# A change to a kernel

A Trainium2 kernel in raw Bass. Each change is traced through the code before it is run; then its result is given, and at the end why.

## The inputs

From the reference program:

~~~python
kernel_name = 'mk_flamingo_gated_d1_seqx_r2_4541a5'
~~~

The reference program's inputs, by name, type and shape:

~~~text
x: float32 [32, 224, 512]
ctx_768: float32 [32, 750, 384]
mask_BxS_bk0: bool [32, 224]
g_xattn: float32 [1]
g_ffn: float32 [1]
L0_xattn_Wq: float32 [512, 512]
L0_xattn_Wkv: float32 [1024, 384]
L0_ffn_w1: float32 [2048, 512]
L0_ffn_b1: float32 [2048]
L0_ffn_w2: float32 [512, 2048]
L0_ffn_b2: float32 [512]
~~~

## The kernel

This version passes the check below. Parts that the changes do not touch are left out, as marked.

~~~python
from contextlib import ExitStack
import concourse.bass as bass
from concourse import mybir
F32, F32R = mybir.dt.float32, mybir.dt.float32r
BF16 = mybir.dt.bfloat16
I32, U8 = mybir.dt.int32, mybir.dt.uint8
I8 = mybir.dt.int8
ALU = mybir.AluOpType
ACT = mybir.ActivationFunctionType
AX = mybir.AxisListType
LN_EPS = 1e-5
RMS_EPS = 1e-5
# ... lines 13 to 15 left out
def gated_cross_attention_bit_ffn(nc, x, ctx_t, mask_row, mask_col, g_xattn, g_ffn,
                                  wq_t, wkv_t, w1_t, b1, w2_t, b2, out):
    B, S, D = x.shape
    C, M = ctx_t.shape[1], ctx_t.shape[2]
    F = w1_t.shape[1]
# ... lines 21 to 23 left out
    DC, CC, FC = D // 128, C // 128, F // 128
    NBLK = 4
# ... lines 26 to 32 left out
    MJ = 6
    MC = M // MJ
    MH = MJ // 2
# ... lines 36 to 46 left out
    assert 2 * DC == QTR and DC * F == FC * D and QTR % 2 == 0 and HPG == 4 and NG == 4 and CC == 3
# ... lines 48 to 50 left out
    with outer:
        def sem(name):
            return outer.enter_context(nc.semaphore(name))
# ... lines 54 to 85 left out
        wq_s = sb("wq_s", [128, DC, D])
        wkv_h, wkv_l = sb("wkv_h", [128, CC, 2 * D], F32R), sb("wkv_l", [128, CC, 2 * D], F32R)
        y = sb("y", [128, CC, M])
        y_h, y_l = sb("y_h", [128, 2, CC, M], F32R), sb("y_l", [128, 2, CC, M], F32R)
# ... lines 90 to 103 left out
        room = held(DC * D) + 2 * held(CC * 2 * D) + held(CC * M) + 2 * held(2 * CC * M)
# ... lines 105 to 150 left out
        wq_raw = stage[:, at:at + DC * D].rearrange("p (c n) -> p c n", c=DC)
        at += DC * D
        wkv_raw = stage[:, at:at + CC * 2 * D].rearrange("p (c n) -> p c n", c=CC)
        ps_score = [banks[:, 2 * BANK * e:2 * BANK * e + M] for e in range(2)]
        ps_pt = [[psum[0:MC, 2 * e + hf, 0:MH * RP] for hf in range(2)] for e in range(2)]
# ... lines 156 to 176 left out
        EARLY = 2
# ... lines 178 to 181 left out
        class Flow:
            def __init__(self, name):
                self.y, self.yh, self.yl, self.yfree = (sem(f"{name}_y"), sem(f"{name}_yh"), sem(f"{name}_yl"),
                                                        sem(f"{name}_yfree"))
                self.k, self.kh, self.kl = sem(f"{name}_k"), sem(f"{name}_kh"), sem(f"{name}_kl")
                self.v, self.va, self.vd = sem(f"{name}_v"), sem(f"{name}_va"), sem(f"{name}_vd")
                self.ld, self.st = [sem(f"{name}_ld{h}") for h in range(2)], [sem(f"{name}_st{h}") for h in range(2)]
                self.x1, self.mom, self.xc = sem(f"{name}_x1"), sem(f"{name}_mom"), sem(f"{name}_xc")
                self.x1b, self.max, self.out = sem(f"{name}_x1b"), sem(f"{name}_max"), sem(f"{name}_out")
            def primed(self):
                return (self.k, self.kh, self.kl, self.v, self.va, self.vd, self.yh, self.yl, self.y, self.yfree, *self.st)
        main, aside = Flow("a"), Flow("s")
        a_mask, a_gin = sem("a_mask"), sem("a_gin")
        a_wq, a_wk, a_wv, a_w = sem("a_wq"), sem("a_wk"), sem("a_wv"), sem("a_w")
# ... lines 196 to 202 stand in the diff
        a_b2 = sem("a_b2")
        own_f = sem("own_f")
        own_ident, own_var, own_dve, own_w = sem("own_ident"), sem("own_var"), sem("own_dve"), sem("own_w")
        s_zero, s_done = sem("s_zero"), sem("s_done")
        c_st, c_end = sem("c_st"), [sem(f"c_end{i}") for i in range(2)]
        met_pe, met_pool, met_sp, met_slow = sem("met_pe"), sem("met_pool"), sem("met_sp"), sem("met_slow")
        class Path:
            def __init__(self, slot):
                self.slot = slot
                self.buf = (xa, xs)[slot]
                self.x, self.st = sem(f"p{slot}_x"), sem(f"p{slot}_st")
                self.mv, self.rstd, self.xn = sem(f"p{slot}_mv"), sem(f"p{slot}_rstd"), sem(f"p{slot}_xn")
                self.xt, self.xe = sem(f"p{slot}_xt"), sem(f"p{slot}_xe")
                self.q, self.qh, self.ql = sem(f"p{slot}_q"), sem(f"p{slot}_qh"), sem(f"p{slot}_ql")
                self.s, self.max, self.exp = sem(f"p{slot}_s"), sem(f"p{slot}_max"), sem(f"p{slot}_exp")
                self.pt, self.pa, self.pd = sem(f"p{slot}_pt"), sem(f"p{slot}_pa"), sem(f"p{slot}_pd")
                self.o, self.oe = sem(f"p{slot}_o"), sem(f"p{slot}_oe")
                self.rows, self.on = sem(f"p{slot}_rows"), sem(f"p{slot}_on")
# ... lines 221 to 223 left out
        last, rest = Path(0), Path(1)
        ONE = 1
        primed = (*main.primed(), *last.primed(), a_w, a_wuse, a_wsum, a_wmm, a_wmean, c_st, *aside.primed(), *rest.primed())
        RB = NBLK - 1
        class Slow:
# ... lines 229 to 234 left out
            def each(self, end, first, work, finish):
                with self.eng.If(self.eng.snap(self.most) > 1):
                    first()
                    with self.eng.Fori(0, end) as b:
                        f = self.eng.value_load(kind[0:1, bass.ds(b, 1)])
                        with self.eng.If(f > 1):
                            work(b, self.eng.snap(self.n))
                            self.eng.reg_add(self.n, self.n, 1)
                        with self.eng.Else():
                            self.eng.sem_inc(met_slow, 1)
                    finish(self.eng.snap(self.n))
                with self.eng.Else():
                    self.eng.sem_inc(met_slow, 1)
# ... lines 248 to 276 left out
        b_bias, b_b1 = sem("b_bias"), sem("b_b1")
        b_xq, b_x1 = [sem(f"b_xq{i}") for i in range(4)], [sem(f"b_x1{i}") for i in range(RING)]
        b_st = [sem(f"b_st{i}") for i in range(2)]
        t_xt, t_xe, t_h, t_he = sem("t_xt"), sem("t_xe"), sem("t_h"), sem("t_he")
        t_g, t_ss, t_hr, t_max, t_hs = sem("t_g"), sem("t_ss"), sem("t_hr"), sem("t_max"), sem("t_hs")
        t_hq, t_ht, t_hp = sem("t_hq"), sem("t_ht"), sem("t_hp")
        t_hd, t_hl = sem("t_hd"), sem("t_hl")
        t_y, t_ye, t_yo = sem("t_y"), sem("t_ye"), sem("t_yo")
        own_ms, own_h = sem("own_ms"), sem("own_h")
        def exists(k):
            return not isinstance(k, int) or 0 <= k < NT
        def is_step(s, n):
            return isinstance(s, int) and s == n
        def is_end(k):
            return isinstance(k, int) and k >= NT - LAG
        def is_early(s):
            return isinstance(s, int) and s < EARLY
        def run_steps(eng, step, first, end):
            for s in range(first, RING):
                step(s, s, 0)
            with eng.Fori(1, NT // RING - 1) as u:
                for j in range(RING):
                    step(eng.snap(u * RING + j), j, u)
            for s in range(NT - RING, end):
                step(s, s % RING, s // RING)
# ... lines 302 to 345 left out
            pool.wait_ge(own_f, 4)
            pool.tensor_scalar(f_q[:, h, :], f_c[:, h, :], -ROUND, 1.0, ALU.add, ALU.mult).then_inc(out_done, 1)
            pool.sem_clear(own_f)
        with nc.Block() as block:
            @block.sync
            def _(sp):
                wkv_in = wkv_t.rearrange("(c p) n -> p c n", p=128)
                sp.dma_start(y[:], ctx_t[0].rearrange("(c p) m -> p c m", p=128)).then_inc(a_y, 16)
                sp.dma_start(wkv_raw[:, :, D:2 * D], wkv_in[:, :, D:2 * D]).then_inc(a_wv, 16)
                sp.dma_start(wkv_raw[:, :, 0:D], wkv_in[:, :, 0:D]).then_inc(a_wk, 16)
# ... lines 356 to 364 stand in the diff
                        sp.wait_ge(a_yl, CC * (b + 2) + ONE)
                        sp.sem_inc(met_sp, 1)
                        sp.dma_start(y[:], ctx_t[bass.ds(b + 2, 1)].rearrange("a (c p) m -> p (a c) m", p=128)).then_inc(a_y, 16)
                    if j == 1 and more_pairs(t, 2):
                        sp.wait_ge(last.xt, t + 2 + ONE)
                        sp.sem_inc(met_sp, 1)
                        load_pair(2 * t + 4)
                def results(b):
                    sp.wait_ge(last.on, b + 1 + ONE)
                    sp.sem_inc(met_sp, 1)
                    sp.dma_start(rows(attn_d, b, RB), attn[0:R, :]).then_inc(last.st, 16)
                    sp.dma_start(vmean_d[bass.ds(b, 1), :], attn[R:RM, :]).then_inc(last.st, 16)
                def ffn_load(q, b, whole, f=main, w=0):
# ... lines 378 to 380 left out
                    for h in range(2):
# ... lines 382 to 389 left out
                        else:
# ... lines 391 to 394 left out
                            sp.dma_start(f_c[R:PT, 1, :], rows(attn_d, b, RB)).then_inc(f.ld[1], 16)
# ... lines 396 to 415 left out
                def slow(b, n):
                    sp.wait_ge(aside.yl, CC * n + ONE)
# ... lines 418 to 431 left out
                def slow_first():
                    sp.wait_ge(a_yl, CC + ONE)
                    sp.wait_ge(s_zero, 1)
                def slow_finish(n):
# ... lines 436 to 440 left out
                slow_sp.each(B, slow_first, slow, slow_finish)
                def step(s, j, u):
                    k = s + 2
                    if exists(k):
                        for i in range(2):
                            if is_step(k, ENDS[i]):
                                for h in range(2):
                                    sp.wait_ge(main.st[h], 32 * (B - 1 + i) + ONE)
                                copy_one(B - 2 + i, c_end[i])
                        slot, n = ring_at(j, u, -2, 4)
                        if exists(k - 4):
                            sp.wait_ge(t_xt, k - 4 + 1)
                            sp.sem_inc(met_sp, 1)
                        sp.dma_start(xq[:, slot, :], xq_d[bass.ds(k * 128, 128), :]).then_inc(b_xq[slot], 16)
                        slot, n = ring_at(j, u, -2, RING)
                        if exists(k - RING):
                            sp.wait_ge(t_yo, k - RING + 1)
                            sp.sem_inc(met_sp, 1)
                        sp.dma_start(x1[:, slot, :], x1_d[bass.ds(k * 128, 128), :]).then_inc(b_x1[slot], 16)
                    if is_step(s, 2):
                        stored(B - 1)
                        ffn_load(B - 1, B - 1, False, main, 1)
                    if is_step(s, NT - RING):
                        ffn_store(B - 2, B - 2)
                    if is_step(s, ENDS[0] - 2):
                        ffn_store(B - 1, B - 1, main, x1_d, xq_d, 1)
                    k = s - LAG - 2
                    if exists(k):
                        sp.wait_ge(t_yo, k + 1)
                        sp.sem_inc(met_sp, 1)
                        sp.dma_start(out_flat[bass.ds(k * 128, 128), :], yo[:, (j - LAG - 2) % 2, :]).then_inc(b_st[(j - LAG - 2) % 2], 16)
                def copies(b, done):
                    sp.dma_start(rows(x1_d, b, 0, NBLK), rows(x1_s, b, 0, NBLK)).then_inc(done, 16)
                    sp.dma_start(rows(xq_d, b, 0, NBLK), rows(xq_s, b, 0, NBLK)).then_inc(done, 16)
# ... lines 475 to 480 left out
                def copy_one(b, done):
                    with sp.If(sp.snap(slow_sp.most) > 1):
                        f = sp.value_load(kind[0:1, b:b + 1])
                        with sp.If(f > 1):
                            copies(b, done)
                            sp.wait_ge(done, 32)
# ... lines 487 to 521 left out
                copier.each(B - 2, copies_first, lambda b, n: copies(b, c_st), copies_finish)
# ... lines 523 to 525 left out
                sp.wait_ge(a_yl, CC * B + ONE)
                step(-2, -2, 0)
                sp.dma_start(b1_row[:], one_row(b1).to_broadcast([128, F])).then_inc(b_bias, 16)
                w2_piece(B - 1, B // 8 - 1, 1)
                step(-1, -1, 0)
                step(0, 0, 0)
                step(1, 1, 0)
# ... lines 533 to 535 left out
                run_steps(sp, step, 2, NT + LAG + 2)
# ... lines 537 to 539 left out
            def _(pool):
# ... lines 541 to 550 left out
                def split_y(b, slot, f=main):
                    for c in range(CC):
                        pool.wait_ge(f.yh, CC * b + c + 1 + ONE)
# ... lines 554 to 615 left out
                def step(s, j, u):
                    k = s - 1
                    if exists(k):
                        c = cols[:, (j - 1) % RING, :]
                        pool.wait_ge(t_ss, k + 1)
                        pool.sem_inc(met_pool, 1)
                        pool.tensor_scalar(c[:, HMS:HMS + 1], c[:, HSS:HSS + 1], 1.0 / F, RMS_EPS, ALU.mult, ALU.add).then_inc(own_ms, 1)
                        pool.wait_ge(own_ms, 1)
                        pool.tensor_tensor(c[:, HR:HR + 1], c[:, HMS:HMS + 1], half[:], ALU.pow).then_inc(t_hr, 1)
                        pool.sem_clear(own_ms)
                    k = s - LAG - 1
                    if exists(k) and not is_end(k):
                        at_, slot = (j - LAG - 1) % 2, (j - LAG - 1) % RING
                        pool.wait_ge(t_ye, k + 1)
                        pool.sem_inc(met_pool, 1)
                        pool.tensor_tensor(yo[:, at_, :], yo[:, at_, :], x1[:, slot, 0:D], ALU.add).then_inc(t_yo, 1)
                    k = s - TURN
                    if exists(k) and not is_step(k, NT - 1):
                        for g in range(2):
                            pool.wait_ge(t_hp, 2 * k + g + 1)
                            if exists(k - 2):
                                pool.wait_ge(t_y, k - 1)
                            pool.sem_inc(met_pool, 1)
                            at_ = slice(FU * g, FU * g + FU)
                            pool.tensor_copy(chunks(hq_t[:, j % 2, at_]), by_chunk(hp_t[:, j % 2, FU // 4 * g:FU // 4 * g + FU // 4].bitcast(I8))).then_inc(t_hd, 1)
                    for h in range(2):
                        if is_step(s, 3 + h):
                            centred(B - 2, h)
                        if is_step(s, 5 + h):
                            rounded(B - 2, h)
                        if is_step(s, 6 + h):
                            centred(B - 1, h, main, 1)
                        if is_step(s, NT - RING + 1 + h):
                            rounded(B - 1, h, main, 1)
                    for h in range(2):
                        if is_step(s, 4):
                            summed(B - 1, h, main, 1)
                def final():
# ... lines 654 to 656 left out
                    step(1, 1, 0)
                def slow(b, n):
# ... lines 659 to 664 left out
                def slow_finish(n):
                    pool.wait_ge(s_done, 1)
                slow_pool = Slow(pool, "pool")
                slow_pool.each(B, lambda: None, slow, slow_finish)
                batches(pool, period, middle, final, 1)
                run_steps(pool, step, EARLY, NT + 1)
            @block.scalar
            def _(act):
                act.dma_start(mask_bytes, mask_row.rearrange("a (b s) -> (a b) s", s=S)).then_inc(a_mrow, 16)
                act.wait_ge(a_zero, 2)
                act.dma_start(xa[0:R, :], rows(x_flat, 0, RB)).then_inc(last.x, 16)
                act.dma_start(xa[RM:RM + R, :], rows(x_flat, 1, RB)).then_inc(last.x, 16)
                act.dma_start(mcol8[0:R, :], mask_col).then_inc(a_mask, 16)
                act.dma_start(mcol8[RM:RM + R, 0:(B - 1) * NBLK], mask_col[:, NBLK:]).then_inc(a_mask, 16)
                act.wait_ge(a_y, 16 + ONE)
                for c in range(CC):
                    act.activation(y_h[:, 0, c, :], y[:, c, :], ACT.Copy).then_inc(a_yh, 1)
                for i, arrived in ((1, a_wv), (0, a_wk)):
# ... lines 683 to 693 stand in the diff
                def heads(p, n):
                    act.wait_ge(p.q, n + 1 + ONE)
                    for s in range(2):
                        for e in range(2):
                            act.activation(q_h[:, s, :, e, :], ps_q[:, :, RM * s:RM * s + RM], ACT.Copy,
                                           scale=head_col[:, e:e + 1]).then_inc(p.qh, 1)
                def next_y(b, j, c):
                    act.wait_ge(a_y, 16 * (b + 3) + ONE)
                    act.wait_ge(a_yfree, b + 1 + ONE)
                    act.activation(y_h[:, j, c, :], y[:, c, :], ACT.Copy).then_inc(a_yh, 1)
                def k_half(m, par, g, hf, f=main):
                    s0, s1 = KH[hf]
                    act.wait_ge(f.k, 2 * NG * m + (2 * g + hf + 1) + ONE)
                    act.activation(k_h[:, g, s0:s1], ps_proj[k_bank[par][g, hf]][:, 0:s1 - s0], ACT.Copy).then_inc(f.kh, 1)
                def v_chunk(m, par, slot, i, f=main):
                    act.wait_ge(f.v, MJ * m + i + 1 + ONE)
                    act.activation(v[:, slot, i, :], ps_proj[v_bank[par][i]][0:MC], ACT.Copy).then_inc(f.va, 1)
# ... lines 711 to 715 left out
                def first_half(p, n1, g, e):
                    act.wait_ge(p.pt, n1 + (2 * (2 * g + e) + 1))
                    act.activation(prob_t[:, g % 2, e, 0:MH, :].rearrange("p j n -> p (j n)"), ps_pt[e][0],
                                   ACT.Copy).then_inc(p.pa, 1)
# ... lines 720 to 750 left out
                    first_half(last, n1, 3, 1)
                    k_half(m, 0, 3, 0)
                    k_half(m, 0, 3, 1)
                def odd(b, t, attends, projects):
                    n0, n1, m = b * NP + ONE, b * (2 * NP) + ONE, b + 1
                    if projects:
                        turned(last, t + 1)
                    if attends:
                        softmax(last, n0, 0, 0)
# ... lines 760 to 765 stand in the diff
                        first_half(last, n1, 0, 1)
                        softmax(last, n0, 1, 0)
                        softmax(last, n0, 1, 1)
                    if projects:
                        k_half(m, 1, 0, 1)
                        v_chunk(m, 1, 0, 2)
                    if attends:
                        first_half(last, n1, 1, 0)
                        first_half(last, n1, 1, 1)
                    if projects:
# ... lines 776 to 779 left out
                    if attends:
                        softmax(last, n0, 2, 0)
                    if projects:
                        k_half(m, 1, 1, 1)
                    if attends:
# ... lines 785 to 787 left out
                    if attends:
                        first_half(last, n1, 2, 0)
                        first_half(last, n1, 2, 1)
                    if projects:
                        v_chunk(m, 1, 0, 4)
                    if attends:
                        softmax(last, n0, 3, 0)
                        softmax(last, n0, 3, 1)
                    if projects:
                        k_half(m, 1, 2, 0)
                        heads(last, t + 1)
                    if attends:
                        first_half(last, n1, 3, 0)
                        first_half(last, n1, 3, 1)
                    if projects:
# ... lines 803 to 814 left out
                def integers(s, j):
                    k = s - 1
                    if exists(k):
                        h, c = (j - 1) % 2, cols[:, (j - 1) % RING, :]
                        act.wait_ge(t_hs, k + 1)
                        if exists(k - 2):
                            act.wait_ge(t_ht, 2 * (k - 2) + 2)
                        act.activation(hq[:, h, :], hid[:, h, :], ACT.Copy, scale=c[:, HS:HS + 1]).then_inc(t_hq, 1)
                def squares(s, j):
                    act.wait_ge(t_g, 2 * s + 2)
                    if exists(s - 1):
# ... lines 826 to 828 left out
                def step(s, j, u):
                    if exists(s):
                        gelu(s, j, 0)
                        gelu(s, j, 1)
                    if is_step(s, NT - 1):
                        squares(s, j)
                        integers(s, j)
                        integers(s + 1, j + 1)
                    elif exists(s):
                        integers(s, j)
                        squares(s, j)
                    k = s - LAG
                    if exists(k) and not is_end(k):
                        at_, c = (j - LAG) % 2, cols[:, (j - LAG) % RING, :]
                        act.wait_ge(t_y, k + 1)
                        if exists(k - 2):
                            at2, n = ring_at(j, u, LAG + 2, 2)
                            act.wait_ge(b_st[at2], 16 * n)
                        act.activation(yo[:, at_, :], ps_y, ACT.Copy, scale=c[:, HDEQ:HDEQ + 1]).then_inc(t_ye, 1)
# ... lines 848 to 864 left out
                def slow(b, n):
                    act.wait_ge(aside.y, 16 * (n + 1) + ONE)
                    act.wait_ge(aside.yfree, n + ONE)
                    for c in range(CC):
                        act.activation(y_h[:, 1, c, :], y[:, c, :], ACT.Copy).then_inc(aside.yh, 1)
# ... lines 870 to 879 left out
                    with act.Fori(0, NBLK) as k:
                        i = act.snap(n * NBLK + k)
                        n0, n1 = act.snap(i * NP + ONE), act.snap(i * (2 * NP) + ONE)
                        turned(rest, i)
                        heads(rest, i)
                        for g in range(NG):
                            for e in range(2):
                                softmax(rest, n0, g, e)
                            for e in range(2):
                                first_half(rest, n1, g, e)
# ... lines 890 to 896 stand in the diff
            def _(dve):
                dve.memset(mcol8[:], 0).then_inc(a_zero, 1)
                dve.memset(xa[:], 0.0).then_inc(a_zero, 1)
                dve.memset(w_sums[:], 0.0).then_inc(a_zero, 1)
                for i in range(HPG):
                    for e in range(2):
                        dve.memset(head_col[HD * i:HD * i + HD, e:e + 1], SCALE if i % 2 == e else 0.0).then_inc(a_head, 1)
                dve.wait_ge(a_mrow, 16)
                dve.tensor_reduce(live_b[:], mask_bytes.rearrange("b (k r) -> b k r", r=R), AX.X, ALU.max).then_inc(a_flag, 1)
                dve.wait_ge(a_flag, 1)
# ... lines 907 to 923 left out
                def normalise(p, n, col):
                    at_ = slice(col, col + 1) if isinstance(col, int) else bass.ds(col, 1)
                    dve.wait_ge(p.rstd, n + 1 + ONE)
                    dve.tensor_tensor(x_keep[:], x_rstd[:], mcol[:, at_], ALU.mult).then_inc(own_dve, 1)
                    dve.wait_ge(own_dve, 1)
                    dve.tensor_scalar(p.buf[:], p.buf[:], x_mv[:, 0:1], x_keep[:], ALU.subtract, ALU.mult).then_inc(p.xn, 1)
                    dve.sem_clear(own_dve)
# ... lines 931 to 949 left out
                def second_half(p, n1, g, e):
                    dve.wait_ge(p.pt, n1 + (2 * (2 * g + e) + 2))
                    dve.tensor_copy(prob_t[:, g % 2, e, MH:MJ, :].rearrange("p j n -> p (j n)"), ps_pt[e][1]).then_inc(p.pd, 1)
# ... lines 953 to 969 left out
                    ffn_moments(dve, h, own_dve, f.mom, w)
                def x1_peak(q, h, f=main, w=0):
                    dve.wait_ge(f.xc, 2 * q + h + 1)
                    ffn_peak(dve, h, f.max, w)
                def weights(b):
                    dve.wait_ge(a_w, 16 * (b + 1) + ONE)
                    dve.tensor_reduce(w_sums[:, bass.ds(b, 1)], w_part[:], AX.X, ALU.add,
                                      apply_absolute_value=True).then_inc(a_wuse, 1)
                moments(last, 0, 32 + ONE)
# ... lines 979 to 988 stand in the diff
                    dve.tensor_tensor(wkv_l[:, :, w], wkv_raw[:, :, w], wkv_h[:, :, w].bitcast(F32), ALU.subtract).then_inc(a_wlo, 1)
                def even(b, t, late):
                    n0, n1, m = b * NP + ONE, b * (2 * NP) + ONE, b + 1
                    ffn = not isinstance(b, int) or b >= 1
                    if more_pairs(t, 1):
                        moments(last, t + 1, 32 * (t + 2) + ONE)
                    negated_max(last, n0, 0, 0)
                    negated_max(last, n0, 0, 1)
                    if more_pairs(t, 1):
                        normalise(last, t + 1, (t + 1) * (2 * NBLK) + RB)
# ... lines 999 to 1037 left out
                def odd(b, t, late, attends, projects):
                    n0, n1, m = b * NP + ONE, b * (2 * NP) + ONE, b + 1
                    if attends:
                        negated_max(last, n0, 0, 0)
                        negated_max(last, n0, 0, 1)
                    if projects:
                        k_half(m, 1, 0, 0)
                    if attends:
                        second_half(last, n1, 0, 0)
                        second_half(last, n1, 0, 1)
                    if projects:
                        v_chunk(m, 1, 0, 1)
                    if attends:
                        negated_max(last, n0, 1, 0)
                        negated_max(last, n0, 1, 1)
                    if projects:
                        k_half(m, 1, 0, 1)
                    if attends:
# ... lines 1056 to 1058 left out
                    if projects:
                        k_half(m, 1, 1, 0)
                    if attends:
# ... lines 1062 to 1068 left out
                    if projects:
                        k_half(m, 1, 1, 1)
                        v_chunk(m, 1, 0, 3)
                    if attends:
# ... lines 1073 to 1078 left out
                    if projects:
                        k_half(m, 1, 2, 0)
                    if attends:
                        second_half(last, n1, 3, 0)
                        second_half(last, n1, 3, 1)
                    if projects:
                        heads(last, t + 1)
                        v_chunk(m, 1, 0, 5)
                    if attends:
                        heads_out(last, b, 2, 1)
                        heads_out(last, b, 3)
                    if projects:
                        k_half(m, 1, 2, 1)
                        k_half(m, 1, 3, 0)
                    if attends:
                        divided(last, b, 32 * b + ONE)
                    if projects:
# ... lines 1096 to 1117 left out
                def widened(s, j, u, i):
                    slot, n = ring_at(j, u, 0, RING)
                    if i == 0:
                        dve.wait_ge(b_x1[slot], 16 * n)
                        if exists(s - 2):
                            dve.wait_ge(t_hq, s - 1)
                    at_ = slice(FU * i, FU * i + FU)
                    dve.wait_ge(t_h, 2 * s + i + 1)
                    dve.scalar_tensor_tensor(out=hid[:, j % 2, at_], in0=ps_h_early if is_early(s) else ps_h[i],
                                             scalar=x1[:, slot, D:D + 1], in1=b1_row[:, at_],
                                             op0=ALU.mult, op1=ALU.add).then_inc(t_he, 1)
                def columns(s, j):
                    k = s - 1
                    if exists(k):
                        c = cols[:, (j - 1) % RING, :]
                        dve.wait_ge(t_hr, k + 1)
                        dve.wait_ge(t_max, k + 1)
                        dve.tensor_scalar(c[:, HCLIP:HCLIP + 1], c[:, HMAX:HMAX + 1], c[:, HR:HR + 1], CLIP,
                                          ALU.mult, ALU.max).then_inc(own_h, 1)
                        dve.wait_ge(own_h, 1)
                        dve.reciprocal(c[:, HINV:HINV + 1], c[:, HCLIP:HCLIP + 1]).then_inc(own_h, 1)
                        dve.tensor_scalar(c[:, HDEQ:HDEQ + 1], c[:, HCLIP:HCLIP + 1], y_out[:], 1.0, ALU.mult, ALU.mult).then_inc(own_h, 1)
                        dve.wait_ge(own_h, 3)
                        dve.tensor_scalar(c[:, HS:HS + 1], c[:, HINV:HINV + 1], LEVELS, c[:, HR:HR + 1],
                                          ALU.mult, ALU.mult).then_inc(t_hs, 1)
                        dve.sem_clear(own_h)
                def inputs(k, j):
                    dve.wait_ge(t_xt, k + 1)
                    dve.tensor_copy(chunks(xq_t[:, j % 2, :]), by_chunk(ps_xb_early if is_early(k - 1) else ps_xb)).then_inc(t_xe, 1)
                def peak(s, j):
                    dve.wait_ge(t_g, 2 * s + 2)
                    dve.tensor_reduce(cols[:, j % RING, HMAX:HMAX + 1], hid[:, j % 2, :], AX.X, ALU.max,
                                      apply_absolute_value=True).then_inc(t_max, 1)
                def finished(k):
                    at_, c = k % 2, cols[:, k % RING, :]
                    dve.wait_ge(t_y, k + 1)
                    dve.wait_ge(t_yo, k)
# ... lines 1155 to 1169 stand in the diff
                            dve.wait_ge(t_ht, 2 * k + g + 1)
                            if is_step(k, NT - 1):
                                dve.wait_ge(t_y, k - 1)
                                dve.tensor_copy(chunks(hq_t[:, j % 2, FU * g:FU * g + FU]), by_chunk(ps_hb[g])).then_inc(t_hl, 1)
                                continue
# ... lines 1175 to 1180 stand in the diff
                        peak(s, j)
                    if isinstance(s, int) and s >= NT:
                        finished(NT - LAG + s - NT)
                    for h in range(2):
                        if is_step(s, 2 + h):
                            x1_moments(B - 2, h)
                        if is_step(s, 4 + h):
                            x1_peak(B - 2, h)
                        if is_step(s, 5 + h):
                            x1_moments(B - 1, h, main, 1)
                        if is_step(s, NT - RING + h):
                            x1_peak(B - 1, h, main, 1)
                def final():
# ... lines 1194 to 1199 left out
                    inputs(0, 0)
# ... lines 1201 to 1207 left out
                    inputs(1, 1)
                    dve.wait_ge(b_b1, 1)
                    widened(0, 0, 0, 0)
# ... lines 1211 to 1215 left out
                    widened(0, 0, 0, 1)
# ... lines 1217 to 1219 left out
                    for e in range(2):
                        second_half(last, n1, 3, e)
                        dve.wait_ge(last.pt, n1 + (2 * (2 * 3 + e) + 1))
                        dve.tensor_copy(prob_t[:, 1, e, 0:MH, :].rearrange("p j n -> p (j n)"), ps_pt[e][0]).then_inc(last.pa, 1)
                    inputs(2, 2)
                    widened(1, 1, 0, 0)
                    heads_out(last, b, 3)
                    peak(0, 0)
                    columns(1, 1)
                    widened(1, 1, 0, 1)
                    divided(last, b, 32 * b + ONE)
                    peak(1, 1)
                def slow(b, n):
# ... lines 1233 to 1243 left out
                    with dve.Fori(0, NBLK) as k:
# ... lines 1245 to 1247 left out
                        normalise(rest, i, b * NBLK + k)
# ... lines 1249 to 1261 left out
                def slow_finish(n):
                    dve.wait_ge(s_done, 1)
                slow_dve.each(B, slow_first, slow, slow_finish)
                batches(dve, period, middle, final, 1)
                run_steps(dve, step, EARLY, NT + LAG)
            @block.tensor
            def _(pe):
# ... lines 1269 to 1278 left out
                def query(p, m):
                    pe.wait_ge(p.xe, m + 1 + ONE)
                    for g in range(NG):
                        for c in range(DC):
                            mm = pe.matmul(ps_q[:, g, :], wq_s[:, c, 128 * g:128 * g + 128], xn_t[:, RP * c:RP * c + RP],
                                           start=(c == 0), stop=(c == DC - 1))
                    mm.then_inc(p.q, 1)
# ... lines 1286 to 1294 left out
                def k_half(par, slot, g, hf, chunks=range(CC), f=main):
# ... lines 1296 to 1298 left out
                    for c in chunks:
                        for n, (ws, ys) in enumerate(((wkv_h, y_h), (wkv_h, y_l), (wkv_l, y_h))):
                            mm = pe.matmul(out_, ws[:, c, w], ys[:, slot, c, s0:s1],
                                           start=(c == 0 and n == 0), stop=(c == CC - 1 and n == 2))
                    if c == CC - 1:
                        mm.then_inc(f.k, 1)
                def v_chunk(par, slot, i, f=main):
                    mcols = slice(MC * i, MC * i + MC)
                    out_ = ps_proj[v_bank[par][i]][0:MC]
                    for c in range(CC):
                        for n, (ys, ws) in enumerate(((y_h, wkv_h), (y_h, wkv_l), (y_l, wkv_h))):
                            mm = pe.matmul(out_, ys[:, slot, c, mcols], ws[:, c, D:],
                                           start=(c == 0 and n == 0), stop=(c == CC - 1 and n == 2))
                    mm.then_inc(f.v, 1)
                def first_v_chunk():
                    out_ = ps_proj[v_bank[1][0]][0:MC]
                    pe.wait_ge(a_whi, 1)
                    for n, (ys, ws, ready, count) in enumerate(((y_h, wkv_h, a_yh, CC + ONE), (y_l, wkv_h, a_yl, CC + ONE), (y_h, wkv_l, a_wlo, 1))):
                        pe.wait_ge(ready, count)
                        for c in range(CC):
                            mm = pe.matmul(out_, ys[:, 0, c, 0:MC], ws[:, c, D:],
                                           start=(c == 0 and n == 0), stop=(c == CC - 1 and n == 2))
                    mm.then_inc(main.v, 1)
                def turn_prob(p, n0, g, e):
                    i = 2 * g + e
                    pe.wait_ge(p.exp, n0 + (i + 1))
                    for hf in range(2):
                        for j in range(MH):
                            jj = MH * hf + j
# ... lines 1328 to 1348 left out
                def even(b, means):
# ... lines 1350 to 1359 left out
                    pe.wait_ge(a_yl, CC * (b + 2) + ONE)
# ... lines 1361 to 1366 left out
                    pe.wait_ge(a_va, MH * m + 1 + ONE)
# ... lines 1368 to 1373 left out
                    pe.wait_ge(a_vd, MH * m + 1 + ONE)
# ... lines 1375 to 1383 left out
                    pe.wait_ge(a_vd, MH * (b + 1) + ONE)
# ... lines 1385 to 1388 left out
                    pe.wait_ge(a_va, MH * m + 2 + ONE)
# ... lines 1390 to 1401 left out
                    pe.wait_ge(a_vd, MH * m + 2 + ONE)
                    k_half(0, 1, 2, 0)
                    pe.wait_ge(a_va, MH * m + 3 + ONE)
# ... lines 1405 to 1409 left out
                    pe.wait_ge(a_vd, MH * m + 3 + ONE)
# ... lines 1411 to 1420 left out
                def odd(b, t, attends, projects):
                    n0, m = b * NP + ONE, b + 1
                    k0 = 2 * NG * m + ONE
                    if attends:
# ... lines 1425 to 1429 left out
                    if projects and not attends:
                        turn(last, t + 1)
                        first_v_chunk()
                    elif projects:
                        turn(last, t + 1)
                        pe.wait_ge(a_yl, CC * (b + 2) + ONE)
                        pe.wait_ge(a_kl, k0)
                        pe.wait_ge(a_wlo, 1)
                        v_chunk(1, 0, 0)
                    if projects:
                        pe.wait_ge(a_wlo, 2)
                        pe.wait_ge(last.xe, t + 2 + ONE)
                        k_half(1, 0, 0, 0)
                    if attends:
# ... lines 1444 to 1446 left out
                    if projects:
                        pe.wait_ge(a_va, MH * m + 1 + ONE)
                        v_chunk(1, 0, 1)
                    if attends:
# ... lines 1451 to 1453 left out
                    if projects:
                        pe.wait_ge(a_kl, k0 + 1)
                        k_half(1, 0, 0, 1)
                        pe.wait_ge(a_vd, MH * m + 1 + ONE)
                        v_chunk(1, 0, 2)
                    if attends:
                        turn_prob(last, n0, 1, 0)
                        turn_prob(last, n0, 1, 1)
                    if projects:
                        pe.wait_ge(a_kl, k0 + 2)
                        k_half(1, 0, 1, 0)
                    if attends:
# ... lines 1466 to 1469 left out
                        pe.wait_ge(a_va, MH * (b + 1) + ONE)
                        pe.wait_ge(a_vd, MH * (b + 1) + ONE)
                        weighted(last, n0, 1, 0)
                        weighted(last, n0, 1, 1)
                    if projects:
                        pe.wait_ge(a_va, MH * m + 2 + ONE)
                        k_half(1, 0, 1, 1)
                        pe.wait_ge(a_kl, k0 + 3)
                        v_chunk(1, 0, 3)
                    if attends:
                        turn_prob(last, n0, 2, 0)
                        turn_prob(last, n0, 2, 1)
                    if projects:
                        pe.wait_ge(a_kl, k0 + 4)
                        v_chunk(1, 0, 4)
                    if attends:
                        turn_out(last, b, 0)
                        turn_out(last, b, 1)
# ... lines 1488 to 1498 stand in the diff
                        turn_prob(last, n0, 3, 1)
                    if projects:
                        pe.wait_ge(a_kl, k0 + 5)
                        v_chunk(1, 0, 5)
                    if attends:
                        weighted(last, n0, 1, 2)
                        weighted(last, n0, 1, 3)
                    if projects:
                        pe.wait_ge(last.ql, 4 * (t + 2) + ONE)
                        k_half(1, 0, 2, 1)
                        pe.wait_ge(a_vd, MH * m + 3 + ONE)
# ... lines 1510 to 1512 left out
                    if attends:
# ... lines 1514 to 1516 left out
                    if projects:
# ... lines 1518 to 1524 left out
                def widened(s, j, i):
                    if i == 0:
                        pe.wait_ge(t_xe, s + 1)
                    if is_early(s):
                        if s > 0 or i > 0:
                            pe.wait_ge(t_he, 2 * s + i)
                    elif exists(s - 1):
                        pe.wait_ge(t_he, 2 * (s - 1) + i + 1)
                    out_ = ps_h_early if is_early(s) else ps_h[i]
                    for o in range(2):
                        at_ = FU * i + BANK * o
                        for c in range(DC):
                            mm = pe.matmul(out_[:, BANK * o:BANK * o + BANK], xq_t[:, j % 2, 128 * c:128 * c + 128],
                                           w1_q[:, c, at_:at_ + BANK], start=(c == 0), stop=(c == DC - 1))
                    mm.then_inc(t_h, 1)
                def inputs(k, j, u):
                    slot, n = ring_at(j, u, 0, 4)
                    pe.wait_ge(b_xq[slot], 16 * n)
                    if exists(k - 1):
                        pe.wait_ge(t_xe, k)
                    out_ = ps_x_early if is_early(k - 1) else ps_x
                    for c in range(DC // 4):
                        mm = pe.transpose(out_[:, 128 * c:128 * c + 128], xq[:, slot, 512 * c:512 * c + 512].bitcast(F32), ident[:])
                    mm.then_inc(t_xt, 1)
                def turned_back(s, j):
                    k = s - TURN
                    if exists(k):
                        pe.wait_ge(t_hq, k + 1)
                        for g in range(2):
                            if exists(k - 1):
# ... lines 1555 to 1559 left out
                def step(s, j, u):
                    if is_end(s - LAG):
                        k = s - LAG
                        if k == NT - LAG:
                            narrowed(k, s)
                        turned_back(s, j)
                        if k > NT - LAG:
                            narrowed(k, s)
                        return
                    if is_step(s, EARLY):
                        pe.wait_ge(last.pa, NP * B + ONE)
                        pe.wait_ge(last.pd, NP * B + ONE)
                    if exists(s):
                        widened(s, j, 0)
                        widened(s, j, 1)
                    turned_back(s, j)
                    if is_step(s, EARLY):
                        pe.wait_ge(last.on, B + ONE)
                        pe.wait_ge(a_wuse, B + ONE)
                    if exists(s + 1):
                        inputs(s + 1, j + 1, u)
                    if not is_end(s - LAG):
                        narrowed(s - LAG, j)
                def narrowed(k, j):
                    if exists(k):
                        if is_end(k):
                            pe.wait_ge(t_he, 2 * NT)
                        elif exists(k - 1):
                            pe.wait_ge(t_ye, k)
                        if is_step(k, NT - 1):
# ... lines 1590 to 1596 left out
                def final():
# ... lines 1598 to 1609 left out
                    inputs(0, 0, 0)
# ... lines 1611 to 1613 left out
                    pe.wait_ge(a_va, MH * B + ONE)
                    pe.wait_ge(a_vd, MH * B + ONE)
                    pe.wait_ge(a_wuse, 3 * (B // 4) + ONE)
                    widened(0, 0, 0)
# ... lines 1618 to 1621 left out
                    inputs(1, 1, 0)
# ... lines 1623 to 1625 left out
                    widened(0, 0, 1)
# ... lines 1627 to 1634 left out
                    widened(1, 1, 0)
# ... lines 1636 to 1639 left out
                    inputs(2, 2, 0)
                    pe.wait_ge(t_xe, 3)
                    weighted(last, n0, 1, 3)
                    widened(1, 1, 1)
                    turn_out(last, b, 3)
                    sums(last)
                def slow(b, n):
                    k0, v0 = pe.snap(n * (2 * NG) + ONE), pe.snap(n * MH + ONE)
                    pe.wait_ge(aside.yl, CC * (n + 1) + ONE)
# ... lines 1649 to 1676 left out
                    pe.wait_ge(aside.va, v0 + MH)
                    pe.wait_ge(aside.vd, v0 + MH)
                    pe.sem_inc(met_pe, 1)
                    with pe.Fori(0, NBLK) as k:
# ... lines 1681 to 1683 left out
                        query(rest, i)
                        pe.wait_ge(rest.ql, 4 * (i + 1) + ONE)
                        for g in range(NG):
                            pe.wait_ge(rest.pa, n0 + 2 * g)
                            pe.wait_ge(rest.pd, n0 + 2 * g)
                            scores(rest, 0, g)
                            for e in range(2):
                                turn_prob(rest, n0, g, e)
                            weighted(rest, n0, 0, g)
                            turn_out(rest, i, g)
                        sums(rest)
                        pe.wait_ge(rest.on, i + 1 + ONE)
# ... lines 1696 to 1702 stand in the diff
                pe.wait_ge(a_const, 4)
                for b in range(-1, B - 1):
                    period(b, b % 2, b // 2, b >= B // 2)
                final()
                run_steps(pe, step, EARLY, NT + LAG)
_LAUNCH = ("x", "ctx_t", "mask_row", "mask_col", "g_xattn", "g_ffn", "wq_t", "wkv_t", "w1_t", "b1", "w2_t", "b2")
def kernel(x, ctx_768, mask_BxS_bk0, g_xattn, g_ffn, L0_xattn_Wq, L0_xattn_Wkv,
           L0_ffn_w1, L0_ffn_b1, L0_ffn_w2, L0_ffn_b2):
    import numpy as np
    import concourse.bacc as bacc
# ... lines 1713 to 1717 left out
    laid_out = dict(
        x=x, ctx_t=np.transpose(ctx_768, (0, 2, 1)),
        mask_row=mask.reshape(1, -1), mask_col=mask.reshape(batches * 4, queries // 4).T,
        g_xattn=g_xattn, g_ffn=g_ffn, wq_t=np.transpose(L0_xattn_Wq), wkv_t=np.transpose(L0_xattn_Wkv),
# ... lines 1722 to 1730 left out
    done = run_bass_kernel_spmd(nc, [arrays], core_ids=[0])
    return done.results[0]["out_rows"]
~~~

## The check

Each version is built for the chip and then run in the instruction-level simulator with its race detector on. The run must end, and the outputs must be finite and agree with the reference within bounds. A version can fail by a data race, a semaphore race, a deadlock, NaN or inf, wrong values, a read of memory that it has not written, or a refusal by the build. The simulator fills memory that was never written with NaN and refuses most reads of bytes that still belong to an earlier tile.

## Change 1, to the kernel above

~~~diff
--- before.py
+++ after.py
@@ -196,7 +196,7 @@
         a_mrow, a_live = sem("a_mrow"), sem("a_live")
         a_const, a_zero, a_head = sem("a_const"), sem("a_zero"), sem("a_head")
         a_gate, a_flag, a_mcol = sem("a_gate"), sem("a_flag"), sem("a_mcol")
-        a_whi, a_wlo, a_wqs = sem("a_whi"), sem("a_wlo"), sem("a_wqs")
+        a_whi, a_wlo, a_wqs, s_wqs = sem("a_whi"), sem("a_wlo"), sem("a_wqs"), sem("s_wqs")
         a_y, a_yh, a_yl, a_yfree = main.y, main.yh, main.yl, main.yfree
         a_kl, a_va, a_vd = main.kl, main.va, main.vd
         a_wuse, a_wsum, a_wmm, a_wmean = sem("a_wuse"), sem("a_wsum"), sem("a_wmm"), sem("a_wmean")
@@ -356,9 +356,9 @@
                 def load_pair(b):
                     sp.dma_start(xa[0:R, :], rows(x_flat, b, RB)).then_inc(last.x, 16)
                     sp.dma_start(xa[RM:RM + R, :], rows(x_flat, b + 1, RB)).then_inc(last.x, 16)
-                sp.dma_start(wq_raw, wq_t.rearrange("(c p) n -> p c n", p=128)).then_inc(a_wq, 16)
                 for i, g in enumerate((g_xattn, g_ffn)):
                     sp.dma_start(gates_in[:, i:i + 1], one_row(g).to_broadcast([128, 1])).then_inc(a_gin, 16)
+                sp.dma_start(wq_raw, wq_t.rearrange("(c p) n -> p c n", p=128)).then_inc(a_wq, 16)
                 sp.dma_start(b2_row[:], one_row(b2).to_broadcast([PT, D])).then_inc(a_b2, 16)
                 def ahead(b, j, t):
                     if loads_ahead(b):
@@ -683,11 +683,12 @@
                     w = slice(D * i, D * i + D)
                     act.wait_ge(arrived, 16)
                     act.activation(wkv_h[:, :, w], wkv_raw[:, :, w], ACT.Copy).then_inc(a_whi, 1)
-                act.wait_ge(a_wq, 16)
-                act.activation(wq_s[:], wq_raw, ACT.Copy).then_inc(a_wqs, 1)
                 act.wait_ge(a_gin, 32)
                 act.activation(gates[:], gates_in[:], ACT.Tanh).then_inc(a_gate, 1)
                 act.wait_ge(a_head, 2 * HPG)
+                def queries_in(done):
+                    act.wait_ge(a_wq, 16)
+                    act.activation(wq_s[:], wq_raw, ACT.Copy).then_inc(done, 1)
                 def turned(p, n):
                     act.wait_ge(p.xt, n + 1 + ONE)
                     act.activation(xn_t[:], ps_xt, ACT.Copy).then_inc(p.xe, 1)
@@ -760,6 +761,9 @@
                         softmax(last, n0, 0, 1)
                     if projects:
                         v_chunk(m, 1, 0, 0)
+                    if not attends:
+                        queries_in(a_wqs)
+                    if projects:
                         k_half(m, 1, 0, 0)
                     if attends:
                         first_half(last, n1, 0, 0)
@@ -890,7 +894,7 @@
                 def slow_finish(n):
                     act.wait_ge(s_done, 1)
                 slow_act = Slow(act, "act")
-                slow_act.each(B, lambda: None, slow, slow_finish)
+                slow_act.each(B, lambda: queries_in(s_wqs), slow, slow_finish)
                 batches(act, period, lambda: None, final)
                 run_steps(act, step, EARLY, NT)
             @block.vector
@@ -979,10 +983,11 @@
                 dve.wait_ge(a_mask, 32)
                 dve.tensor_copy(mcol[:], mcol8[:]).then_inc(a_mcol, 1)
                 for c in range(CC):
+                    if c == CC - 1:
+                        dve.wait_ge(a_mcol, 1)
+                        normalise(last, 0, RB)
                     dve.wait_ge(a_yh, c + 1 + ONE)
                     dve.tensor_tensor(y_l[:, 0, c, :], y[:, c, :], y_h[:, 0, c, :].bitcast(F32), ALU.subtract).then_inc(a_yl, 1)
-                dve.wait_ge(a_mcol, 1)
-                normalise(last, 0, RB)
                 for n, i in enumerate((1, 0)):
                     w = slice(D * i, D * i + D)
                     dve.wait_ge(a_whi, n + 1)
@@ -1155,15 +1160,7 @@
                     dve.wait_ge(b_st[at_], 16 * (k // 2))
                     dve.scalar_tensor_tensor(out=yo[:, at_, :], in0=ps_y_end[k - (NT - LAG)], scalar=c[:, HDEQ:HDEQ + 1],
                                              in1=x1[:, k % RING, 0:D], op0=ALU.mult, op1=ALU.add).then_inc(t_yo, 1)
-                def step(s, j, u):
-                    if exists(s):
-                        widened(s, j, u, 0)
-                    if is_step(s, EARLY):
-                        inputs(s + 1, j + 1)
-                        widened(s, j, u, 1)
-                    if exists(s) and not is_step(s, EARLY):
-                        widened(s, j, u, 1)
-                    columns(s, j)
+                def words(s, j):
                     k = s - TURN
                     if exists(k):
                         for g in range(2):
@@ -1175,6 +1172,15 @@
                             if exists(k - 2):
                                 dve.wait_ge(t_hd, 2 * (k - 2) + g + 1)
                             dve.tensor_copy(hp_t[:, j % 2, FU // 4 * g:FU // 4 * g + FU // 4], ps_hp[g]).then_inc(t_hp, 1)
+                def step(s, j, u):
+                    if exists(s):
+                        widened(s, j, u, 0)
+                    if is_step(s, EARLY):
+                        inputs(s + 1, j + 1)
+                    if exists(s):
+                        widened(s, j, u, 1)
+                    columns(s, j)
+                    words(s, j)
                     if exists(s + 1) and not is_step(s, EARLY):
                         inputs(s + 1, j + 1)
                     if exists(s):
@@ -1488,11 +1494,15 @@
                         pe.wait_ge(last.pa, n0 + 6)
                         pe.wait_ge(last.pd, n0 + 6)
                         scores(last, 1, 3)
+                    if not attends:
+                        pe.wait_ge(a_va, MH * m + 3 + ONE)
+                        pe.wait_ge(a_wqs, 1)
+                        query(last, t + 1)
                     if projects:
                         pe.wait_ge(a_vd, MH * m + 2 + ONE)
                         k_half(1, 0, 2, 0)
+                    if attends and projects:
                         pe.wait_ge(a_va, MH * m + 3 + ONE)
-                        pe.wait_ge(a_wqs, 1)
                         query(last, t + 1)
                     if attends:
                         turn_prob(last, n0, 3, 0)
@@ -1696,7 +1706,7 @@
                         pe.sem_inc(met_pe, 1)
                 def slow_first():
                     pe.wait_ge(a_wlo, 2)
-                    pe.wait_ge(a_wqs, 1)
+                    pe.wait_ge(s_wqs, 1)
                 def slow_finish(n):
                     pe.wait_ge(s_done, 1)
                 slow_pe.each(B, slow_first, slow, slow_finish)
~~~

### Trace

1. The hunks, in order.
   - A new semaphore `s_wqs`.
   - SP: the `wq_raw` load (`a_wq`) now follows the two `gates_in` loads (`a_gin`).
   - ScalarE: the copy `wq_s <- wq_raw` leaves the prologue and becomes `queries_in(done)`.
   - ScalarE `odd`: `queries_in(a_wqs)` between `v_chunk(m, 1, 0, 0)` and `k_half(m, 1, 0, 0)` when `not attends`.
   - ScalarE slow path: `first` becomes `queries_in(s_wqs)`.
   - VectorE: `normalise(last, 0, RB)` moves in front of the third `y_l` subtraction.
   - VectorE: the word copies of `step` become `words(s, j)`, and the `EARLY` branches are folded.
   - TensorE `odd`: in the first period `query` (bank of `ps_q`) precedes `k_half(1, 0, 2, 0)`; the `a_wqs` wait stays only there.
   - TensorE `slow_first` waits on `s_wqs`.

2. Semaphore supply. Each `Flow` has 20, two give 40. Each `Path` has 20, two give 40. The other printed names add roughly 70. The core has 256, of which some are reserved. `s_wqs` is created once and gets at most one increment.

3. SP reorder. `a_gin` still receives 2 x 16 = 32 and `act.wait_ge(a_gin, 32)` needs both loads. `a_wq` still receives 16 from one DMA. The semaphores are separate, so the order of issue carries no meaning. The destinations `gates_in` and `wq_raw` are different tensors. Closed by the full-count waits.

4. ScalarE prologue. Does anything between the old place and the new one need `wq_s`? The gate Tanh, `a_head` and the slow path follow. Only TensorE's `query` reads `wq_s`, in the slow path and in the periods. `act.wait_ge(a_gin, 32)` no longer stands behind the `a_wq` wait, so `a_gate` can only come earlier.

5. Slow path, taken. Act runs `first()` inside `If(most > 1)`: wait `a_wq` 16, copy, `s_wqs` = 1. TensorE's `slow_first` waits `a_wlo` 2 and `s_wqs` 1, then `query(rest, i)` reads `wq_s`. `a_wlo` 2 needs `a_whi` 2, which Act raised in its prologue before reaching the slow code, so no cycle forms. Had `a_wqs` stayed in `slow_first`, TensorE would wait for an increment that Act makes only in the main period; the new name avoids it.

6. Slow path, not taken. Neither `first()` runs; `s_wqs` stays 0 and nobody waits for it. Closed by both being inside the same branch of `each`.

7. Second write of `wq_s` after a taken slow path. Does it race with TensorE's slow `query` reads? Act runs `slow_finish`: `act.wait_ge(s_done, 1)` before `batches`. The increment of `s_done` is in omitted lines. TensorE's own slow body ends with `pe.wait_ge(rest.on, i + 1 + ONE)`, and the last attention output is computed from its queries; a done signal raised after the results would follow those reads. The same values are written anyway.

8. Does `wq_raw` still hold the weights at the later read? It is a slice of `stage`. What shares the bytes of `stage`, and what gates the first overwrite, is left out. The printed raw slices (`wkv_raw`) are read by VectorE until `a_wlo` 2, before the first `k_half` of TensorE. The new read comes right after Act's first `v_chunk`, about the same time. No printed line overwrites `stage` before it, so this remains an open risk and not a finding.

9. ScalarE main order, b = -1 (`-1 % 2` is 1, `odd`; attends False, projects True, m = 0, t = -1).
   - `turned(last, 0)` waits `last.xt` 1 + ONE.
   - `v_chunk(0, 1, 0, 0)` waits `main.v` 1 + ONE, from `first_v_chunk`, which needs `a_whi` 1, `a_yh`, `a_yl` and `a_wlo` 1. None of these depends on `wq_s`.
   - `queries_in(a_wqs)` waits `a_wq` 16, then increments.
   - The remaining halves and chunks follow.
   TensorE's `a_wqs` wait comes after `v_chunk(1, 0, 4)`. Everything Act needs to reach `queries_in` is already issued. No cycle.

10. TensorE order in that period. Before: `a_vd` 2 + ONE, `k_half(1,0,2,0)`, `a_va` 3 + ONE = 4, `a_wqs`, query. Now: `a_va` 4, `a_wqs` 1, query, `a_vd` 3, `k_half`. Act's three chunks are i = 0, 2, 4, so `a_va` 4 means chunk 4 is evacuated; TensorE issued chunk 4 earlier, and Act's `v_chunk(m, 1, 0, 4)` stands before its `k_half(m, 1, 2, 0)` and `heads`. So Act never waits for the withheld `k_half` before giving this count.

11. Could `ps_q` lie in the bank of v chunk 3, which the dropped-in-front `a_vd` wait protected? `ps_q` is `[128, NG, RP]` fp32 with NG = 4; RP at most 128 gives 4 x 128 x 4 = 2048 bytes, one bank. The `a_va` 3 wait stands immediately before `query`, and the `a_vd` 2 wait immediately before `k_half(1,0,2,0)`, so the waits pair chunk 4 with `ps_q` and chunk 3 with k(2,0). The later `pe.wait_ge(last.ql, 4 * (t + 2) + ONE)` before `k_half(1, 0, 2, 1)` shows that k(2,1) reuses `ps_q`. The bank tables are left out, but these pairings leave k(2,0) and `ps_q` apart.

12. Consumers after the swap. Act: `k_half(m, 1, 2, 0)` waits `f.k` 5 + ONE, then `heads` waits `last.q` 1 + ONE. VectorE: its own `k_half(m, 1, 2, 0)`, then `heads`. Both arrive; k increments are still made in order, since `query` increments only `p.q`. TensorE's later `last.ql` wait comes after both are issued. No cycle.

13. Later periods: `if attends and projects` keeps `a_va` then query after `k_half`. The missing `a_wqs` wait is covered by TensorE's first period, since `wq_s` is written no more. A last period with attends and not projects queries nothing, as before.

14. `normalise` placement. At c = 2: `a_mcol` 1 comes from the copy just above; `last.rstd` 1 + ONE comes from the pool after `moments(last, 0, ...)`, already issued. Does the pool need `y_l[2]` first? Its prologue is left out; printed `split_y` waits on `yh` only. `x_keep` has its `own_dve` wait, then `sem_clear`. The third subtraction then waits `a_yh` 3 + ONE and raises `a_yl` to 3 + ONE. `xa`, `x_keep` and `y_l` are separate. The next `y` load waits `a_yl`, after every read of `y`.

15. `words` extraction. At s = EARLY: widened 0, inputs, widened 1, columns, words: the old order. At other s: widened 0, widened 1, columns, words, inputs, as before. At s >= NT, `exists(s)` is false and both widened calls drop out. `continue` stays inside the `for g` loop, and `k` is not used by the printed tail of `step`. The instruction stream is unchanged.

16. Weighing. The riskiest new accesses are the late read of `wq_raw`, whose overlay is unseen, and the early `query` into `ps_q`, closed by `pe.wait_ge(a_va, MH * m + 3 + ONE)`. No fault follows from the printed lines; a pass is forecast, with a race over `stage` the main remaining possibility.

Verdict before the run: it passes the check (chance of passing: 82 in 100).

### Result

The version passed the check. It also gave the right result on a Trainium2 chip.

## Why change 1 passed

A near version deadlocked:

~~~text
DeadlockException: Deadlock detected!
simulate(): machine quiescent with 53 timeline(s) still parked — deadlock:
  core 0 I-2006: parked on SemWait { wait: SyncWait { sync_type: semaphore, id: 115, ant_name: Some("a_mom"), wait_mode: sem_ge_imm, wait_value: Some(1), wait_reg: None }, receive_overhead_ns: 8 }
  core 0 I-246: parked on SemWait { wait: SyncWait { sync_type: semaphore, id: 117, ant_name: Some("a_x1b"), wait_mode: sem_ge_imm, wait_value: Some(1), wait_reg: None }, receive_overhead_ns: 0 }
[cut]
~~~

From that version to this one:

~~~diff
--- before.py
+++ after.py
@@ -764,4 +764,5 @@
                     if not attends:
                         queries_in(a_wqs)
+                    if projects:
                         k_half(m, 1, 0, 0)
                     if attends:
~~~

The new copy splits ScalarE's block in `odd`. `if not attends: queries_in(a_wqs)` holds only in the first period, while `k_half(m, 1, 0, 0)` must run in every period that projects. The second `if projects:` restores that.

The near version lacks this line, so `k_half(m, 1, 0, 0)` falls under `if not attends:`. It runs at b = -1 and is skipped at b = 1, where both flags hold. ScalarE then never makes that `.then_inc(f.kh, 1)`, although TensorE still issues `k_half(1, 0, 0, 0)`. TensorE's next half stands behind `pe.wait_ge(a_kl, k0 + 1)`. VectorE likely raises `a_kl` only after the high part is counted; its `k_half` is left out. The stall would spread from there.

The message names waits for `a_mom` and `a_x1b` at value 1, the first FFN counts. These are likely downstream victims. The rule comes from the code: the increments on `f.kh` must match the projecting periods.

In the first period, `act.wait_ge(a_wq, 16)` needs only a DMA, and TensorE reaches `pe.wait_ge(a_wqs, 1)` after work that does not need `wq_s`.

The trace in hindsight. The forecast was right. Step 9 decided it for b = -1, with steps 10 and 12 for the swapped query. Step 13 covered later periods on TensorE only; the trace nowhere checked that ScalarE's `k_half(m, 1, 0, 0)` keeps its own `if projects:` when `attends` is true, and that is where the near version broke. Steps 7, 8, 11 and 14 rested on left-out lines: who raises `s_done`, what shares `stage`, the bank tables, and the pool's prologue. The pass settles for the simulator that the late `wq_raw` read and the early `query` raise no race in this run. Whether the run takes the slow path is not printed, so step 7 stays argued from the code.

To carry over. When a one-time action is inserted into the middle of a guarded block, check for each combination of the flags that every statement behind it still runs under its old guard, and count its semaphore increments in a middle period as well as the first.
